# A change to a kernel

A Trainium2 kernel in Tile. Each change is traced through the code before it is run; then its result is given, and at the end why.

## The inputs

The reference program's inputs, by name, type and shape:

~~~text
x: float32 [8, 256, 128]
ctx_512: float32 [8, 1601, 64]
L0_xattn_Wq: float32 [128, 128]
L0_xattn_bq: float32 [128]
L0_xattn_Wk: float32 [64, 128]
L0_xattn_bk: float32 [128]
L0_xattn_Wv: float32 [64, 128]
L0_xattn_bv: float32 [128]
L0_xattn_Wo: float32 [128, 128]
L0_xattn_bo: float32 [128]
L0_ffn_gamma1: float32 [128]
L0_ffn_Wq: float32 [128, 128]
L0_ffn_bq: float32 [128]
L0_ffn_Wdown: float32 [128, 64]
L0_ffn_bdown: float32 [64]
L0_ffn_Wup: float32 [64, 256]
L0_ffn_bup: float32 [256]
L0_ffn_Wo: float32 [128, 128]
L0_ffn_bo: float32 [128]
L0_ffn_gamma2: float32 [128]
L0_ffn_Wg: float32 [128, 8]
L0_ffn_bg: float32 [8]
L0_ffn_We: float32 [8, 128, 128]
L1_xattn_Wq: float32 [128, 1024]
L1_xattn_Wk: float32 [64, 1024]
L1_xattn_Wv: float32 [64, 1024]
L1_xattn_Wo: float32 [1024, 128]
L1_xattn_bo: float32 [128]
L1_ffn_w1: float32 [512, 128]
L1_ffn_conv_w: float32 [512, 1, 3]
L1_ffn_conv_b: float32 [512]
L1_ffn_w2: float32 [128, 512]
L2_xattn_Wq: float32 [128, 128]
L2_xattn_bq: float32 [128]
L2_xattn_Wk: float32 [64, 128]
L2_xattn_bk: float32 [128]
L2_xattn_Wv: float32 [64, 128]
L2_xattn_bv: float32 [128]
L2_ffn_macro_w: float32 [128, 4]
L2_ffn_micro_w: float32 [4, 128, 2]
L2_ffn_gate_w: float32 [8, 128, 256]
L2_ffn_up_w: float32 [8, 128, 256]
L2_ffn_down_w: float32 [8, 256, 128]
L3_xattn_Wq: float32 [128, 128]
L3_xattn_Wkv: float32 [256, 64]
L3_xattn_Wo: float32 [128, 128]
L3_ffn_gate_w: float32 [32, 128]
L3_ffn_gate_bias: float32 [32]
L3_ffn_w_gate: float32 [32, 64, 128]
L3_ffn_w_up: float32 [32, 64, 128]
L3_ffn_w_down: float32 [32, 128, 64]
L3_ffn_sh_gate: float32 [128, 128]
L3_ffn_sh_up: float32 [128, 128]
L3_ffn_sh_down: float32 [128, 128]
~~~

## The kernel

This version passes the check below. Parts that the changes do not touch are left out, as marked.

~~~python
from contextlib import ExitStack, contextmanager
import concourse.bass as bass
import concourse.tile as tile
from concourse import mybir
from concourse.masks import make_identity
from concourse._compat import with_exitstack
F32 = mybir.dt.float32
F32R = mybir.dt.float32r
AF = mybir.ActivationFunctionType
ALU = mybir.AluOpType
AX = mybir.AxisListType
P = 128
D = 128
DC = 64
NB = 8
LQ = 256
QT = LQ // P
LK = 1601
NC = (LK + P - 1) // P
LAST = LK - (NC - 1) * P
MAGIC = 12582912.0
TAKEN = -3.0e38
KW = LK + 1
RING = 4
@with_exitstack
def decoder_kernel(ctx: ExitStack, tc: tile.TileContext, a: dict, out: bass.AP):
    nc = tc.nc
    PS = bass.MemoryType.PSUM
    const = ctx.enter_context(tc.tile_pool(name="const", bufs=1))
# ... lines 30 to 36 left out
    def psum(**bufs):
        with ExitStack() as es:
            for n, k in bufs.items():
                ps[n] = es.enter_context(tc.tile_pool(name=f"ps_{n}", bufs=k, space=PS))
            yield
            ps.clear()
    def pm():
        return ps["m"].tile([P, 512], F32, tag="m", name="pm")
    def po():
        return ps["o"].tile([P, 512], F32, tag="o", name="o")
# ... lines 47 to 66 left out
    ident = const.tile([P, P], F32, name="ident")
# ... lines 68 to 96 left out
    X = []
# ... lines 98 to 102 left out
    wait.append(True)
# ... lines 104 to 130 left out
    b1o = rows("L1_xattn_bo", D)
    w1r = load("L1_ffn_w1", [P, 4, D], a["L1_ffn_w1"].rearrange("(c p) d -> p c d", p=P))
    cw = load("L1_ffn_conv_w", [P, 4, 3], a["L1_ffn_conv_w"].rearrange("(c p) o k -> p c (o k)", p=P))
    cb = const.tile([P, 4, 1], F32, name="conv_b")
    dma(out=cb, in_=a["L1_ffn_conv_b"].rearrange("(c p o) -> p c o", p=P, o=1))
    w2r = load("L1_ffn_w2", [P, 4, P], a["L1_ffn_w2"].rearrange("d (c p) -> d c p", p=P))
# ... lines 137 to 142 left out
    b2v = rows("L2_xattn_bv", D)
# ... lines 144 to 162 left out
    def flip(dst, src):
        m, n = src.shape
        pt = pm()
        nc.tensor.transpose(pt[0:n, 0:m], src, ident[0:m, 0:m])
        nc.scalar.copy(dst, pt[0:n, 0:m])
    def flip_tokens(pool, src, name, gamma=None):
        pt = pm()
        for j in range(QT):
            nc.tensor.transpose(pt[:, j * P:(j + 1) * P], src[:, j, :], ident)
        t = pool.tile([P, LQ], F32, tag=name, name=name)
        if gamma is None:
            nc.vector.tensor_copy(t, pt[:, 0:LQ])
        else:
            nc.vector.tensor_scalar(t, pt[:, 0:LQ], gamma, None, ALU.mult)
        return t
    def layernorm(pool, b):
        st = pool.tile([P, QT, 6], F32, tag="ln_st", name="ln_st")
        mv = pool.tile([P, QT, 2], F32, tag="ln_mv", name="ln_mv")
        rs = pool.tile([P, QT], F32, tag="ln_rs", name="ln_rs")
        y = pool.tile([P, QT, D], F32, tag="ln_y", name="ln_y")
        for j in range(QT):
            nc.vector.bn_stats(st[:, j, :], X[b][:, j, :])
        for j in range(QT):
            nc.vector.bn_aggr(mv[:, j, :], st[:, j, :])
        nc.scalar.activation(rs, mv[:, :, 1], AF.Sqrt, bias=eps_ln, scale=1.0)
        nc.vector.reciprocal(rs, rs)
        for j in range(QT):
            nc.vector.tensor_scalar(y[:, j, :], X[b][:, j, :], mv[:, j, 0:1], rs[:, j:j + 1],
                                    ALU.subtract, ALU.mult)
        return y
    def layernorm_all(pool, bs=range(NB)):
        n = len(bs)
        st = pool.tile([P, n, QT, 6], F32, name=f"la_st{n}")
        mv = pool.tile([P, n, QT, 2], F32, name=f"la_mv{n}")
        rs = pool.tile([P, n, QT], F32, name=f"la_rs{n}")
        for i, b in enumerate(bs):
            for j in range(QT):
                nc.vector.bn_stats(st[:, i, j, :], X[b][:, j, :])
        for i in range(n):
            for j in range(QT):
                nc.vector.bn_aggr(mv[:, i, j, :], st[:, i, j, :])
        nc.scalar.activation(rs, mv[:, :, :, 1], AF.Sqrt, bias=eps_ln, scale=1.0)
        nc.vector.reciprocal(rs, rs)
        return mv[:, :, :, 0], rs
    def normalise(pool, b, mean, rs):
        y = pool.tile([P, QT, D], F32, tag="ln_y", name="ln_y")
        for j in range(QT):
            nc.vector.tensor_scalar(y[:, j, :], X[b][:, j, :], mean[:, j:j + 1], rs[:, j:j + 1],
                                    ALU.subtract, ALU.mult)
        return y
    def normalise_of(pool, b, stats):
        return normalise(pool, b, stats[0][:, b, :], stats[1][:, b, :])
    I32 = mybir.dt.int32
    def guess(pool, x, name):
        r = pool.tile([P, x.shape[-1]], F32, tag=name, name=name)
        i = r.bitcast(I32)
        nc.vector.tensor_scalar(i, x.bitcast(I32), 1, None, ALU.logical_shift_right)
        nc.vector.tensor_scalar(i, i, -1, 0x5f3759df, ALU.mult, ALU.add)
        return r
    def refine(pool, r, x, name, eng=nc.gpsimd):
        t = pool.tile([P, x.shape[-1]], F32, tag=name, name=name)
        for _ in range(3):
            eng.tensor_tensor(t, r, r, ALU.mult)
            eng.tensor_tensor(t, t, x, ALU.mult)
            eng.tensor_scalar(t, t, -0.5, 1.5, ALU.mult, ALU.add)
            eng.tensor_tensor(r, r, t, ALU.mult)
    def moments(pool, b):
        st = pool.tile([P, QT, 6], F32, tag="mo_st", name="mo_st")
        mv = pool.tile([P, QT, 2], F32, tag="mo_mv", name="mo_mv")
        var = pool.tile([P, QT], F32, tag="mo_var", name="mo_var")
        for j in range(QT):
            nc.vector.bn_stats(st[:, j, :], X[b][:, j, :])
        for j in range(QT):
            nc.vector.bn_aggr(mv[:, j, :], st[:, j, :])
        nc.vector.tensor_scalar(var, mv[:, :, 1], 1e-5, None, ALU.add)
        return mv[:, :, 0], var
    def deviation(pool, b):
        mean, var = moments(pool, b)
# ... lines 241 to 253 stand in the diff
            es.enter_context(psum(s=4, t=2, o=1, m=1))
            es.enter_context(tc.manual_schedule())
            A = one.tile([P, n_heads, 2, DC], F32, name="A")
            B = one.tile([P, n_heads, D], F32, name="B")
            ct, v, y, yT, q, own = {}, {}, {}, {}, {}, {}
            def load_batch(b):
                ct[b] = two.tile([P, KW], F32R, tag="ct", name="ct")
                nc.sync.dma_start(out=ct[b].bitcast(F32), in_=ctd[b])
                v[b] = two.tile([P, NC, DC], F32, tag="v", name="v")
                load_context(v[b], b)
            load_batch(0)
# ... lines 265 to 293 stand in the diff
                yT[b] = flip_tokens(two, y[b], "yT")
            def query(b, h):
                pt = pm()
                nc.tensor.matmul(pt[:, 0:LQ], lhsT=A[:, h, :, :].rearrange("p s c -> p (s c)"), rhs=yT[b],
                                 start=True, stop=True)
                hi, lo = q[b, h] = [two.tile([P, LQ], F32R, tag=n, name=n) for n in ("qh", "ql")]
                src = pt[:, 0:LQ]
                if bias is None:
                    return (lambda: nc.scalar.copy(hi, src),
                            lambda: nc.vector.tensor_tensor(lo, src, hi.bitcast(F32), ALU.subtract))
                qb, kb, kb0 = bias
                for j in range(QT):
                    nc.tensor.matmul(pt[:, LQ + j:LQ + j + 1], lhsT=yT[b][:, j * P:(j + 1) * P], rhs=kb,
                                     start=True, stop=True)
                def low():
                    nc.vector.scalar_tensor_tensor(lo, src, qb, hi.bitcast(F32), ALU.add, ALU.subtract)
                    own[b] = two.tile([P, QT], F32, tag="own", name="own")
                    nc.vector.tensor_scalar(own[b], pt[:, LQ:LQ + QT], kb0, None, ALU.add)
                return lambda: nc.scalar.activation(hi, src, AF.Identity, bias=qb, scale=1.0), low
            jobs = [(b, h, j) for b in range(NB) for h in range(n_heads) for j in range(QT)]
            per_b = n_heads * QT
            st, e, ls, tail = {}, {}, {}, {}
            BANK = [(at, min(512, LK - at)) for at in range(0, LK, 512)]
            def scores(n, c):
                b, h, j = jobs[n]
                st[n, c] = ps["s"].tile([P, 512], F32, tag="s", name="st")
                at, w = 512 * c, min(512, KW - 512 * c)
                for i in range(2):
                    nc.tensor.matmul(st[n, c][:, 0:w], lhsT=q[b, h][i][:, j * P:(j + 1) * P],
                                     rhs=ct[b][:, at:at + w], start=(i == 0), stop=(i == 1))
            def maximum(n, c):
                if c == 0:
                    ls[n] = two.tile([P, 12], F32, tag="ls", name="ls", bufs=3)
                nc.vector.tensor_reduce(ls[n][:, c:c + 1], st[n, c][:, 0:BANK[c][1]], AX.X, ALU.max)
# ... lines 328 to 341 left out
            def turn(n, i):
                t = ps["t"].tile([P, 512], F32, tag="t", name="t")
                p = turned[n, i] = two.tile([P, 512], F32, tag="pt", name="pt", bufs=5)
                cs = range(4 * i, min(4 * i + 4, NC))
                m = P if cs[-1] < NC - 1 else LAST
                for c in cs:
                    nc.tensor.transpose(t[0:m, (c - 4 * i) * P:(c - 4 * i + 1) * P], e[n][:, c * P:c * P + m], ident)
                w = P * len(cs)
                (nc.scalar.copy if i < 2 else nc.vector.tensor_copy)(p[0:m, 0:w], t[0:m, 0:w])
            o = {}
            def values(n, cs):
                b, h, j = jobs[n]
                if cs[0] == 0:
                    o[n] = po()
                for c in cs:
                    m = P if c < NC - 1 else LAST
                    half = slice(DC * (c % 2), DC * (c % 2) + DC)
                    nc.tensor.matmul(o[n][half, 0:P], lhsT=v[b][0:m, c, :],
                                     rhs=turned[n, c // 4][0:m, (c % 4) * P:(c % 4 + 1) * P],
                                     start=(c < 2), stop=(c >= NC - 2))
            def sums(n):
                nc.vector.tensor_reduce(ls[n][:, 9:10], ls[n][:, 5:9], AX.X, ALU.add)
                nc.vector.reciprocal(ls[n][:, 9:10], ls[n][:, 9:10])
            def take(n):
                tail[n] = two.tile([P, P], F32, tag="os", name="os")
                nc.scalar.copy(tail[n], o[n][:, 0:P])
# ... lines 368 to 370 left out
            def add(n):
                b, h, j = jobs[n]
                nc.vector.scalar_tensor_tensor(X[b][:, j, :], o[n][:, P:P + D], ls[n][:, 9:10], X[b][:, j, :],
                                               ALU.mult, ALU.add)
            last = len(jobs) - 1
            loads, measures, starts, beside = {}, {}, {}, {}
            for b in range(NB):
# ... lines 378 to 388 stand in the diff
                        load_batch(b)
                    for b in measures.get(n, []):
                        measure(b)
                    for b in starts.get(n, []):
                        start_batch(b)
                        turn_y(b)
            for f in (*query(0, 0), *query(*jobs[2][0:2])):
# ... lines 396 to 400 left out
            for n, (b, h, j) in enumerate(jobs):
                more = n < last
                for k in loads.get(n, []):
                    load_batch(k)
                if more:
# ... lines 406 to 408 left out
                turn(n, 0)
                turn(n, 1)
# ... lines 411 to 413 left out
                for k in measures.get(n, []):
                    measure(k)
                for k in starts.get(n, []):
                    start_batch(k)
                    turn_y(k)
                if j == 1 and n + 3 <= last:
                    for f in query(*jobs[n + 3][0:2]):
                        f()
                if more:
                    exponentials(n + 1)
# ... lines 424 to 439 stand in the diff
        hb = mask.shape[1]
        mk = two.tile([P, hb, DC], F32, tag="mk", name="mk")
        nc.vector.tensor_tensor(mk, wkT[:, None, :].to_broadcast([P, hb, DC]),
                                mask[:, :, None].to_broadcast([P, hb, DC]), ALU.mult)
        pt = pm()
        pv = pt[:, 0:hb * DC].rearrange("p (h c) -> p h c", c=DC)
        nc.tensor.matmul(pt[:, 0:hb * DC], lhsT=wqT, rhs=mk.rearrange("p h c -> p (h c)"), start=True, stop=True)
        for s in range(2):
            nc.vector.tensor_scalar(A[:, h0:h0 + hb, s, :], pv, scale, None, ALU.mult)
        mv = two.tile([P, hb, 2, DC], F32, tag="mv", name="mv")
# ... lines 450 to 452 left out
        pt = po()
# ... lines 454 to 457 left out
    def maps1(one, two, A, B):
        def part(k):
            qk1, ov1 = big["1"]
            wqT = two.tile([P, P], F32, tag="wqT", name="wqT")
            wkT = two.tile([P, DC], F32, tag="wkT", name="wkT")
            wvT = two.tile([P, DC], F32, tag="wvT", name="wvT")
            pt = ps["t"].tile([P, 512], F32, tag="t", name="t")
            nc.tensor.transpose(pt[:, 0:P], qk1[:, k, :], ident)
            nc.tensor.transpose(pt[:, P:P + DC], qk1[0:DC, 8 + k, :], ident[0:DC, 0:DC])
            nc.tensor.transpose(pt[:, P + DC:2 * P], ov1[0:DC, 8 + k, :], ident[0:DC, 0:DC])
            nc.scalar.copy(wqT, pt[:, 0:P])
            nc.scalar.copy(wkT, pt[:, P:P + DC])
            nc.scalar.copy(wvT, pt[:, P + DC:2 * P])
            fold(two, A, B, 2 * k, wqT, wkT, wvT, ov1[:, k, :], heads2, 64 ** -0.5)
        return [lambda k=k: part(k) for k in range(8)]
    def maps2(one, two, A, B):
        def whole():
            wqT, wkT = (two.tile([P, P], F32, tag=n, name=n) for n in ("wqT", "wkT"))
# ... lines 476 to 491 left out
    def narrow(wq, wkT, wvT, wo, bq, bk, bv, bo, first):
        scale = 8 ** -0.5
        with ExitStack() as es:
            one = es.enter_context(tc.tile_pool(name="na1", bufs=1))
            two = es.enter_context(tc.tile_pool(name="na2", bufs=2))
# ... lines 497 to 505 left out
            y, yT, ct, raw, khl, qhl, od, sums, rs, ot, stats = ({} for _ in range(11))
# ... lines 507 to 535 left out
            def make_ct(b, ahead=False):
                nat = {}
                def cut(at, w):
# ... lines 539 to 541 left out
                    dst, src = n[0:m, 0:c1 - c0, :, :], raw[b][0:m, c0:c1, :]
# ... lines 543 to 548 left out
                def turn(at, w):
                    pt = bank()
                    c0 = at // P
                    for c in range(c0, -(-(at + w) // P)):
                        m = P if c < NC - 1 else LAST
                        nc.tensor.transpose(pt[:, c * P - at:c * P - at + m],
                                            nat[at][0:m, c - c0, :, :].rearrange("p s d -> p (s d)").bitcast(F32),
                                            ident[0:m, 0:m])
                    nc.scalar.copy(ct[b][:, at:at + w], pt[:, 0:w])
                    if at + w == LK:
                        nc.scalar.copy(ct[b][:, LK:KW], pt[:, w - 1:w])
                        nc.sync.dma_start(out=ctd[b], in_=ct[b].bitcast(F32))
# ... lines 561 to 583 left out
            def make_y(b, ahead=False):
                mean, rstd = stats[b]
# ... lines 586 to 592 left out
            def turn_y(b):
                pt = bank()
                for j in range(QT):
                    nc.tensor.transpose(pt[:, j * P:(j + 1) * P], y[b][:, j, :], ident)
                yT[b] = one.tile([P, LQ], F32, name="yT")
                nc.scalar.copy(yT[b], pt[:, 0:LQ])
# ... lines 599 to 624 left out
            def place(n, t, spread=False):
                b, i = divmod(n, 4)
                src = slice(32 * i + 16 * t, 32 * i + 16 * t + 16)
# ... lines 628 to 666 left out
            def finish(b):
                def invert(x):
                    if x == 0:
                        rs[b] = one.tile([P, LQ], F32, name="rs")
                        ot[b] = one.tile([P, LQ], F32, name="ot")
                    at = slice(x * P, (x + 1) * P)
# ... lines 673 to 732 left out
            before = []
            steps = (NC + 1) // 2
            more = maxima(1)
            for n in range(units):
# ... lines 737 to 745 left out
                done = 0
                beside = []
# ... lines 748 to 786 left out
                def values(c, e, cell=cell, i=i, v=v, b=b):
# ... lines 788 to 790 left out
                    for g in range(4):
                        h = 4 * i + g
                        at = 2 * D * c + 32 * (h // 2) + 2 * (h % 2)
                        nc.tensor.matmul(cell["o"][32 * g:32 * g + 32, :], lhsT=v[0:m, at:at + 32],
                                         rhs=e[0:m, g, c % 2, :], start=(c == 0), stop=(c == NC - 1))
                    if c == NC - 1:
                        os = two.tile([P, LQ], F32, tag="os", name="os")
                        nc.scalar.copy(os, cell["o"])
                        at = slice(32 * i, 32 * i + 32)
                        nc.sync.dma_start(out=od[b][at, :], in_=os[0:P:4, :])
                        nc.sync.dma_start(out=sums[b][at, :], in_=os[1:P:4, :])
                for p in range(steps):
                    e = two.tile([P, 4, 2, LQ], F32, tag="e", name="e")
                    for t in range(2):
                        score(p, t, e)
                        if before:
                            before.pop(0)()
                        while beside and (beside[0][0] * 2 * steps < 2 * p + t + 1 or p * t == steps - 1):
                            beside.pop(0)[1]()
                        for f in ms[done:due[2 * p + t]]:
                            f()
                        done = due[2 * p + t]
                    before = [lambda c=c, e=e, values=values: values(c, e)
                              for c in range(2 * p, min(2 * p + 2, NC))]
            for f in before + finish(NB - 1):
# ... lines 816 to 823 left out
    def attn3():
        def flipped(i):
            def make(pb, t):
                pt = pb()
                nc.tensor.matmul(pt[:, 0:P], lhsT=w3kv[:, i, :, :].rearrange("p s d -> p (s d)"), rhs=ident,
                                 start=True, stop=True)
                nc.vector.tensor_copy(t, pt[:, 0:P])
            return make
        with tc.tile_pool(name="w3", bufs=1) as p:
            w3qT, w3oT = (p.tile([P, P], F32, name=n) for n in ("w3qT", "w3oT"))
            with psum(m=2):
# ... lines 835 to 841 stand in the diff
        def tile_(name, shape):
            t[name] = p.tile(shape, F32, tag=f"f0_{name}", name=f"f0_{name}")
            return t[name]
        def both(n):
            return [slice(j * n, (j + 1) * n) for j in range(QT)]
        def turn(name):
            pt = t["pt"] = pm()
            for j, to in enumerate(both(P)):
                nc.tensor.transpose(pt[:, to], t[name][:, j, :], ident)
        def tokens_times(name, w, n):
            pt = t["pt"] = pm()
            for at, to in zip(both(P), both(n)):
                nc.tensor.matmul(pt[:, to], lhsT=t[name][:, at], rhs=w, start=True, stop=True)
        def plus(name, n, other):
            nc.vector.tensor_tensor(tile_(name, [P, QT, n]), t["pt"][:, 0:QT * n].rearrange("p (j d) -> p j d", d=n),
                                    other, ALU.add)
# ... lines 858 to 863 left out
        def mean_square():
            nc.vector.tensor_scalar(t["ss"], t["ss"], 1.0 / D, 1e-6, ALU.mult, ALU.add)
            t["rs"] = guess(p, t["ss"], "f0_rs")
        def scaled(name, to):
            refine(p, t["rs"], t["ss"], "f0_nt")
            out = tile_(to, [P, QT, D])
            for j in range(QT):
                nc.gpsimd.tensor_scalar(out[:, j, :], t[name][:, j, :], t["rs"][:, j:j + 1], None, ALU.mult)
        def first_moments():
            t["mean"], t["var"] = moments(p, b)
            t["rv"] = guess(p, t["var"], "f0_rv")
        def evict(name, gamma=None):
            out = tile_(name, [P, LQ])
            nc.scalar.activation(out, t["pt"][:, 0:LQ], AF.Copy if gamma is None else AF.Identity,
                                 scale=1.0 if gamma is None else gamma)
        def down():
            t["pt"] = pm()
            nc.tensor.matmul(t["pt"][0:64, 0:LQ], lhsT=wdn, rhs=t["hT"], start=True, stop=True)
        def down_bias():
            nc.scalar.activation(tile_("dT", [64, LQ]), t["pt"][0:64, 0:LQ], AF.Identity, bias=bdn, scale=1.0)
        def fold_sum(out, pr, n):
            m = pr.shape[1]
            while n > 1:
                n //= 2
                to = out if n == 1 else p.tile([P, 1024], F32, tag=f"f0_half{m * n}", name="half")[:, 0:m * n]
                if n > 1:
                    to = to.rearrange("p (m d) -> p m d", d=n)
                    nc.gpsimd.tensor_tensor(to, pr[:, :, 0:n], pr[:, :, n:2 * n], ALU.add)
                else:
                    nc.gpsimd.tensor_tensor(to, pr[:, :, 0], pr[:, :, 1], ALU.add)
# ... lines 894 to 900 stand in the diff
            flat = pr.rearrange("p (m c) -> p m c", c=shape[3])
            if fast:
                nc.vector.tensor_reduce(out, flat, AX.X, ALU.add)
            else:
                fold_sum(out, flat, shape[3])
        def among_heads():
            att = tile_("att", [P, QT * H, H])
            for j in range(QT):
                qj = t["q"][:, j, :].rearrange("p (h d) -> p h d", d=HD)
                kj = t["kv"][:, j, :].rearrange("p (g s d) -> p g s d", s=2, d=HD)[:, :, 0, :]
                products(att[:, j * H:(j + 1) * H, :].rearrange("p h g -> p (h g)"), j, [P, H, H, HD],
                         qj[:, :, None, :], kj[:, None, :, :])
        def of_values():
            mix = tile_("mix", [P, QT, D])
            for j in range(QT):
                aj = t["att"][:, j * H:(j + 1) * H, :]
                vj = t["kv"][:, j, :].rearrange("p (g s d) -> p s d g", s=2, d=HD)[:, 1, :, :]
                products(mix[:, j, :], j, [P, H, HD, H], aj[:, :, None, :], vj[:, None, :, :])
        def largest(name, n):
            m = t[name].shape[1]
            nc.vector.tensor_reduce(tile_(name + "_m", [P, m]), t[name], AX.X, ALU.max)
# ... lines 922 to 924 left out
        def inverse(name):
            nc.vector.tensor_reduce(t[name + "_m"], t[name], AX.X, ALU.add)
            nc.vector.reciprocal(t[name + "_m"], t[name + "_m"])
        def gates():
            plus("gate", E, rows_of(bfg, E))
            largest("gate", E)
            combine(nc.vector, "gate", E, ALU.subtract)
        def mixture(j, i):
            t["pt"] = pm()
            nc.tensor.matmul(t["pt"], lhsT=t["h2T"][:, j * P:(j + 1) * P],
                             rhs=wfe[:, 4 * i:4 * i + 4, :].rearrange("d e f -> d (e f)"), start=True, stop=True)
        def weigh(j, i):
            for e in range(4):
                nc.vector.scalar_tensor_tensor(X[b][:, j, :], t["pt"][:, e * D:(e + 1) * D],
                                               t["gate"][:, j, 4 * i + e:4 * i + e + 1], X[b][:, j, :],
                                               ALU.mult, ALU.add)
        def y2_done():
            scaled("y2", "h2")
            nc.gpsimd.tensor_tensor(X[b], X[b], t["y2"], ALU.add)
        def exponent(name, s):
            nc.scalar.activation(t[name], t[name], AF.Exp, scale=s)
        steps = {
            0: dict(dve=first_moments, pool=lambda: refine(p, t["rv"], t["var"], "f0_nt")),
            1: dict(dve=lambda: t.update(y=normalise(p, b, t["mean"], t["rv"])), act=lambda: squares("y")),
            2: dict(dve=mean_square, pool=lambda: scaled("y", "h")),
            3: dict(pe=lambda: turn("h"), act=lambda: evict("hT", g1),
                    pool=lambda: nc.gpsimd.tensor_tensor(tile_("yb", [P, QT, D]), t["y"], rows_of(bfo, D), ALU.add)),
            4: dict(pe=lambda: tokens_times("hT", wfq, D), dve=lambda: plus("q", D, rows_of(bfq, D))),
            5: dict(pe=down, act=down_bias),
            6: dict(pe=lambda: tokens_times("dT", wup, 2 * D), dve=lambda: plus("kv", 2 * D, rows_of(bup, 2 * D)),
                    pool=among_heads),
            10: dict(dve=lambda: largest("att", H), pool=lambda: combine(nc.gpsimd, "att", H, ALU.subtract)),
            11: dict(act=lambda: exponent("att", scale)),
            12: dict(dve=lambda: inverse("att"), pool=lambda: (combine(nc.gpsimd, "att", H, ALU.mult), of_values())),
            17: dict(pe=lambda: turn("mix"), act=lambda: evict("mixT")),
            18: dict(pe=lambda: tokens_times("mixT", wfo, D), dve=lambda: plus("y2", D, t["yb"]),
                     act=lambda: squares("y2")),
            19: dict(dve=mean_square, pool=y2_done),
            20: dict(pe=lambda: turn("h2"), act=lambda: evict("h2T", g2)),
            21: dict(pe=lambda: tokens_times("h2T", wfg, E), dve=gates, act=lambda: exponent("gate", 1.0)),
            22: dict(pe=lambda: mixture(0, 0),
                     dve=lambda: (inverse("gate"), combine(nc.vector, "gate", E, ALU.mult), weigh(0, 0))),
        }
# ... lines 968 to 975 stand in the diff
        nc.vector.tensor_scalar(sm[:, 0:1], pt[:, 0:1], 1.0 / (P * 512), 1e-5, ALU.mult, ALU.max)
# ... lines 977 to 1043 stand in the diff
    def first_k(pool, s, n, k, tri):
        big_ = [P, T, n, n]
        mine = s[:, :, :, None].to_broadcast(big_)
        other = s[:, :, None, :].to_broadcast(big_)
        gt = pool.tile(big_, F32, tag=f"gt{n}", name="gt")
        eq = pool.tile(big_, F32, tag=f"eq{n}", name="eq")
        for t in range(T):
# ... lines 1051 to 1057 left out
        m = chosen[0] = pool.tile([P, T, n], F32, tag=f"first{n}", name="first")
        nc.vector.tensor_reduce(m, gt, AX.X, ALU.add)
        nc.vector.tensor_scalar(m, m, float(k), None, ALU.is_lt)
    def route2(pool, s):
# ... lines 1062 to 1064 left out
        nc.vector.reciprocal(r, r)
        nc.vector.tensor_tensor(r, r, macro, ALU.mult)
        sm = pool.tile([P, T, 4], F32, name="sm")
        nc.vector.tensor_tensor(sm, micro[:, :, :, 0], micro[:, :, :, 1], ALU.add)
        nc.vector.tensor_scalar(sm, sm, 1e-9, None, ALU.add)
        nc.vector.reciprocal(sm, sm)
# ... lines 1071 to 1076 left out
        for e in range(2):
            nc.vector.tensor_tensor(cv[:, :, :, e], micro[:, :, :, e], sm, ALU.mult)
            nc.vector.tensor_tensor(cv[:, :, :, e], cv[:, :, :, e], full, ALU.mult)
        yield comb
    def route3(pool, s):
        E, G, W = 32, 8, 4
        sc = pool.tile([P, T, E], F32, name="sc")
# ... lines 1084 to 1112 left out
        sm = pool.tile([P, T], F32, name="sm")
# ... lines 1114 to 1119 left out
    def make_sel(sel, n_e):
        wide = 2048 // n_e
# ... lines 1122 to 1126 left out
    def experts(wr, n_r, route, n_e, wg, wu, wd, sel, shared):
        W = T * P
        LAG = 6
        with ExitStack() as es:
            one = es.enter_context(tc.tile_pool(name="exw", bufs=1))
# ... lines 1132 to 1141 left out
            yT, combT, act, o = {}, {}, {}, {}
            def prepare(k):
                fast = k == 0
# ... lines 1145 to 1148 left out
                var = p.tile([P, T], F32, name="var")
# ... lines 1150 to 1156 left out
                rs = guess(p, var, "ex_rs")
# ... lines 1158 to 1169 left out
                yT[k] = p.tile([P, W], F32, name="yT")
# ... lines 1171 to 1206 left out
            def down(k, c):
                if c == 0:
                    o[k] = po()
                nc.tensor.matmul(o[k], lhsT=chunks[c][2], rhs=act.pop((k, c)), start=(c == 0), stop=(c == nch - 1))
# ... lines 1211 to 1249 left out
    def prepare3():
        raw, turned = {}, {}
        pats = (("gate", "e i h -> (e i) h"), ("up", "e i h -> (e i) h"), ("down", None))
        def fetch(n):
            name, pat = pats[n]
            t = raw[n] = bigtile(f"raw_{name}", tag="pair", bufs=2)
            if pat is None:
                nc.sync.dma_start(out=t.rearrange("h c (e i) -> h (c e) i", e=2),
                                  in_=a[f"L3_ffn_w_{name}"].rearrange("e h i -> h e i"))
            else:
                nc.sync.dma_start(out=t, in_=a[f"L3_ffn_w_{name}"].rearrange(pat).rearrange("(c p) h -> p c h", p=P))
        def turn(n, c):
            if c == 0:
                turned[n] = bigtile(f"T{n}", tag="pair", bufs=2)
            pt = pm()
            for i in range(4):
                nc.tensor.transpose(pt[:, i * P:(i + 1) * P], raw[n][:, c + i, :], ident)
            nc.scalar.copy(turned[n][:, c:c + 4, :].rearrange("p c m -> p (c m)"), pt)
            if c == 12:
                nc.sync.dma_start(out=w3d[n], in_=turned[n])
        def others():
            flip(wr3, wr3r)
            for i in range(3):
                flip(shr[:, i, :], shr[:, i, :])
        def selection():
            t = bigtile("sel3", tag="pair", bufs=2)
            make_sel(t[0:DC], 32)
            nc.sync.dma_start(out=sel3d, in_=t[0:DC])
        parts = []
        for n in range(3):
            parts.append(lambda n=n: fetch(n))
            parts += [lambda n=n, c=c: turn(n, c) for c in range(0, 16, 4)]
        return parts + [others, selection]
    wr3 = const.tile([P, 32], F32, name="L3_routes")
    def select2():
        sel = bigtile("sel2", F32R, tag="pair", bufs=2)
        ones_and_zeros = bigtile("sel2_raw", tag="pair", bufs=2)
        make_sel(ones_and_zeros[0:DC], 8)
        nc.scalar.copy(sel[0:DC], ones_and_zeros[0:DC])
        nc.gpsimd.memset(sel[DC:P].bitcast(F32), 0.0)
        return sel
    def ffn3():
        w = [bigtile(f"w3_{i}") for i in range(3)]
        sel = bigtile("sel3", F32R, tag="pair", bufs=1)
        nc.gpsimd.memset(sel[DC:P].bitcast(F32), 0.0)
        for c in range(0, 16, 4):
            for i in range(2):
                nc.sync.dma_start(out=w[i][:, c:c + 4, :], in_=w3d[i][:, c:c + 4, :])
            if c == 4:
                nc.sync.dma_start(out=sel[0:DC].bitcast(F32), in_=sel3d)
                nc.sync.dma_start(out=w[2], in_=w3d[2])
        experts(wr3, 32, route3, 32, *w, sel, shr)
# ... lines 1302 to 1312 stand in the diff
        ffn3()
    for b in range(NB):
        nc.sync.dma_start(out=out[b].rearrange("(j p) d -> p j d", p=P), in_=X[b])
_OUT = (NB, LQ, D)
def build(shapes):
    import concourse.bacc as _bacc
    nc = _bacc.Bacc("TRN2", target_bir_lowering=False, num_devices=1)
    a = {n: nc.dram_tensor(f"in_{n}", s, F32, kind="ExternalInput").ap() for n, s in shapes.items()}
# ... lines 1321 to 1324 left out
def kernel(**inputs):
    import numpy as _np
    from concourse.bass_utils import run_bass_kernel_spmd as _run
    arrays = {f"in_{n}": _np.ascontiguousarray(v) for n, v in inputs.items()}
    nc = build({n: v.shape for n, v in inputs.items()})
    r = _run(nc, [arrays], core_ids=[0])
    return r.results[0]["out_0"]
~~~

## The check

Each version is built for the chip and then run in the instruction-level simulator with its race detector on. The run must end, and the outputs must be finite and agree with the reference within bounds. A version can fail by a data race, a semaphore race, a deadlock, NaN or inf, wrong values, a read of memory that it has not written, or a refusal by the build. The simulator fills memory that was never written with NaN and refuses most reads of bytes that still belong to an earlier tile. Tile gives a tile its slot at its first write; tiles of one tag take their slots in the order in which the code first writes them, while other ready work may be reordered; a deadlock over slots is found when the kernel is built.

## Change 1, to the kernel above

~~~diff
--- before.py
+++ after.py
@@ -241,13 +241,19 @@
         rs = guess(pool, var, "dv_rs")
         refine(pool, rs, var, "dv_t")
         return mean, rs
+    EARLY, LATE = ("pe", "act0", "dve"), ("act", "pool")
+    def run(steps, names):
+        for name in names:
+            for step in steps:
+                if name in step:
+                    step[name]()
     def split(hi, lo, src):
         nc.scalar.copy(hi, src)
         nc.vector.tensor_tensor(lo, src, hi.bitcast(F32), ALU.subtract)
     def split_biased(hi, lo, src, bias):
         nc.scalar.activation(hi, src, AF.Identity, bias=bias, scale=1.0)
         nc.vector.scalar_tensor_tensor(lo, src, bias, hi.bitcast(F32), ALU.add, ALU.subtract)
-    def wide(n_heads, make_maps, bo, before=None):
+    def wide(n_heads, make_maps, bo, before=None, extra=None):
         with ExitStack() as es:
             one = es.enter_context(tc.tile_pool(name="wi1", bufs=1))
             two = es.enter_context(tc.tile_pool(name="wi2", bufs=2))
@@ -265,29 +271,30 @@
             steps = {}
             if before is not None:
                 bp = es.enter_context(tc.tile_pool(name="before", bufs=1))
-                steps = {b: before(bp, b) for b in range(NB)}
+                steps = {b: before(bp, b) for b in range(1, NB)}
             with tc.tile_pool(name="fold", bufs=2) as fp:
+                if before is not None:
+                    steps[0] = before(bp, 0, fp)
                 bias = None
                 maps = make_maps(one, fp, A, B)
                 if steps:
                     todo = [steps[0][k] for k in sorted(steps[0])]
                     for x, step in enumerate(todo):
-                        for ph in ("pe", "dve", "act", "pool"):
-                            if ph in step:
-                                step[ph]()
+                        run([step], EARLY + LATE)
                         for f in maps[x * len(maps) // len(todo):(x + 1) * len(maps) // len(todo)]:
                             bias = f() or bias
                 else:
                     for f in maps:
                         bias = f() or bias
+            more_steps = extra(es) if extra is not None else {}
+            for n in sorted(more_steps):
+                if n < 0:
+                    run(more_steps[n], EARLY + LATE)
             stats = {}
-            if before is None:
-                everything = layernorm_all(one)
             def measure(b):
-                if before is not None:
-                    stats[b] = deviation(two, b)
+                stats[b] = deviation(two, b)
             def start_batch(b):
-                y[b] = normalise(two, b, *stats[b]) if before is not None else normalise_of(two, b, everything)
+                y[b] = normalise(two, b, *stats[b])
                 if bo is not None:
                     nc.gpsimd.tensor_tensor(X[b], X[b], bo[:, None, :].to_broadcast([P, QT, D]), ALU.add)
             def turn_y(b):
@@ -378,11 +385,13 @@
                 first = b * per_b
                 if b:
                     loads.setdefault(first - max(2, per_b // 2), []).append(b)
-                measures.setdefault(first - 6, []).append(b)
-                starts.setdefault(first - 4, []).append(b)
+                measures.setdefault(first - min(6, 2 + per_b), []).append(b)
+                starts.setdefault(first - min(4, 1 + per_b), []).append(b)
                 if b and steps:
                     for k, step in steps[b].items():
                         beside.setdefault(first - per_b + k, []).append(step)
+            for n, more in more_steps.items():
+                beside.setdefault(n, []).extend(more)
             for n in sorted({*loads, *measures, *starts}):
                 if n < 0:
                     for b in loads.get(n, []):
@@ -424,16 +433,10 @@
                 turn(n, 2)
                 turn(n, 3)
                 sums(n)
-                for ph in ("pe", "dve"):
-                    for step in beside.get(n, []):
-                        if ph in step:
-                            step[ph]()
+                run(beside.get(n, []), EARLY)
                 values(n, range(NC))
                 take(n)
-                for ph in ("act", "pool"):
-                    for step in beside.get(n, []):
-                        if ph in step:
-                            step[ph]()
+                run(beside.get(n, []), LATE)
             project(last)
             add(last)
     def fold(two, A, B, h0, wqT, wkT, wvT, wo, mask, scale):
@@ -835,7 +838,7 @@
                 flip(w3qT, w3q)
                 flip(w3oT, w3o)
             narrow(w3qT, flipped(0), flipped(1), w3oT, None, None, None, None, False)
-    def ffn0(p, b):
+    def ffn0(p, b, fast_pool=None):
         H, HD, E = 16, 8, 8
         scale = HD ** -0.5
         t = {}
@@ -894,7 +897,8 @@
                 pr = to
         def products(out, j, shape, x, y):
             fast = b == 0 and j == 1
-            pr = p.tile([P, H * H * HD], F32, tag=f"f0_pr{fast}", name="pr")
+            pr = (fast_pool if fast else p).tile([P, H * H * HD], F32, tag=f"f0_pr{fast}", name="pr",
+                                                 bufs=1)
             (nc.vector if fast else nc.gpsimd).tensor_tensor(
                 pr.rearrange("p (a b c) -> p a b c", b=shape[2], c=shape[3]), x.to_broadcast(shape), y.to_broadcast(shape),
                 ALU.mult)
@@ -968,8 +972,7 @@
         for k, (j, i) in ((23, (0, 1)), (24, (1, 0)), (25, (1, 1))):
             steps[k] = dict(pe=lambda j=j, i=i: mixture(j, i), dve=lambda j=j, i=i: weigh(j, i))
         return steps
-    def ternary(one, w, name):
-        sm = one.tile([P, 2], F32, tag=name, name=name)
+    def ternary(w, sm, scaled):
         nc.vector.tensor_reduce(sm[:, 0:1], w, AX.X, ALU.add, apply_absolute_value=True)
         pt = pm()
         nc.tensor.matmul(pt[:, 0:1], lhsT=ones, rhs=sm[:, 0:1], start=True, stop=True)
@@ -977,67 +980,136 @@
         nc.vector.reciprocal(sm[:, 1:2], sm[:, 0:1])
         nc.vector.tensor_scalar(w, w, sm[:, 1:2], MAGIC, ALU.mult, ALU.add)
         nc.vector.tensor_scalar(w, w, MAGIC, -1.0, ALU.subtract, ALU.max)
-        nc.vector.tensor_scalar(w, w, 1.0, sm[:, 0:1], ALU.min, ALU.mult)
-    def scales(pool, src, n, name):
-        sc = pool.tile([P, 2, n], F32, tag=name, name=name)
-        nc.vector.tensor_reduce(sc[:, 1, :], src, AX.X, ALU.max, apply_absolute_value=True)
-        nc.vector.tensor_scalar(sc[:, 1, :], sc[:, 1, :], 1e-5, None, ALU.max)
-        nc.vector.reciprocal(sc[:, 0, :], sc[:, 1, :])
-        nc.vector.tensor_scalar(sc[:, 0, :], sc[:, 0, :], 127.0, None, ALU.mult)
-        nc.vector.tensor_scalar(sc[:, 1, :], sc[:, 1, :], 1.0 / 127.0, None, ALU.mult)
-        return sc
-    def ffn1(beside):
-        with ExitStack() as es:
-            one = es.enter_context(tc.tile_pool(name="f1w", bufs=1))
-            p = es.enter_context(tc.tile_pool(name="f1", bufs=2))
-            ternary(one, w1r.rearrange("p c d -> p (c d)"), "sm1")
-            ternary(one, w2r.rearrange("p c d -> p (c d)"), "sm2")
-            w1T = one.tile([P, 4, P], F32, name="w1T")
-            w2T = one.tile([P, 4, D], F32, name="w2T")
+        nc.vector.tensor_scalar(w, w, 1.0, sm[:, 0:1] if scaled else None, ALU.min, *([ALU.mult] if scaled else []))
+    sm12 = const.tile([P, 2, 2], F32, name="sm12")
+    w2T = const.tile([P, 4, D], F32R, name="w2T")
+    magic = const.tile([P, 2], F32, name="magic")
+    nc.vector.memset(magic[:, 0:1], MAGIC)
+    nc.vector.memset(magic[:, 1:2], -MAGIC)
+    def ffn1_weights():
+        t = {}
+        def turn(w):
+            t["pt"] = pm()
             for c in range(4):
-                flip(w1T[:, c, :], w1r[:, c, :])
-                flip(w2T[:, c, :], w2r[:, c, :])
-            for b in range(NB):
-                y = layernorm(p, b)
-                sc = scales(p, y, QT, "sc")
-                for j in range(QT):
-                    nc.vector.tensor_scalar(y[:, j, :], y[:, j, :], sc[:, 0, j:j + 1], MAGIC, ALU.mult, ALU.add)
-                    nc.vector.tensor_scalar(y[:, j, :], y[:, j, :], MAGIC, -128.0, ALU.subtract, ALU.max)
-                    nc.vector.tensor_scalar(y[:, j, :], y[:, j, :], 127.0, sc[:, 1, j:j + 1], ALU.min, ALU.mult)
-                yT = flip_tokens(p, y, "yT")
-                g = p.tile([P, 4, LQ], F32, name="g")
+                nc.tensor.transpose(t["pt"][:, c * P:(c + 1) * P], w[:, c, :], ident)
+        def take(dst):
+            nc.scalar.copy(dst.rearrange("p c d -> p (c d)"), t["pt"])
+        def flat(w):
+            return w.rearrange("p c d -> p (c d)")
+        return [dict(pe=lambda: ternary(flat(w1r), sm12[:, 0, :], True)),
+                dict(pe=lambda: ternary(flat(w2r), sm12[:, 1, :], False)),
+                dict(pe=lambda: turn(w1r), act=lambda: take(w1r)),
+                dict(pe=lambda: turn(w2r), act=lambda: take(w2T))]
+    def ffn1(p, b):
+        t = {}
+        def scales(at, src, half):
+            sc = t["sc"] = p.tile([P, 2, QT], F32, name="f1_sc") if at[0] == 0 else t["sc"]
+            up, dn = (sc[:, i, at[0]:at[-1] + 1] for i in range(2))
+            nc.vector.tensor_reduce(dn, src, AX.X, ALU.max, apply_absolute_value=True)
+            nc.vector.tensor_scalar(dn, dn, 0.5 if half else 1.0, 1e-5, ALU.mult, ALU.max)
+            nc.vector.reciprocal(up, dn)
+            nc.vector.tensor_scalar(up, up, 63.5 if half else 127.0, None, ALU.mult)
+            if half:
+                nc.vector.tensor_scalar(dn, dn, 1.0 / 127.0, sm12[:, 1, 0:1], ALU.mult, ALU.mult)
+            else:
+                nc.vector.tensor_scalar(dn, dn, 1.0 / 127.0, None, ALU.mult)
+        def start():
+            t["mean"], t["var"] = moments(p, b)
+            t["rs"] = guess(p, t["var"], "f1_rs")
+        def norm():
+            refine(p, t["rs"], t["var"], "f1_nt")
+            y = t["y"] = p.tile([P, QT, D], F32, name="f1_y")
+            for j in range(QT):
+                nc.gpsimd.tensor_scalar(y[:, j, :], X[b][:, j, :], t["mean"][:, j:j + 1], t["rs"][:, j:j + 1],
+                                        ALU.subtract, ALU.mult)
+        def quantise():
+            y, sc = t["y"], t["sc"]
+            for j in range(QT):
+                nc.gpsimd.tensor_scalar(y[:, j, :], y[:, j, :], sc[:, 0, j:j + 1], MAGIC, ALU.mult, ALU.add)
+                nc.gpsimd.tensor_scalar(y[:, j, :], y[:, j, :], MAGIC, sc[:, 1, j:j + 1], ALU.subtract, ALU.mult)
+        def turn_y():
+            t["pt"] = pm()
+            for j in range(QT):
+                nc.tensor.transpose(t["pt"][:, j * P:(j + 1) * P], t["y"][:, j, :], ident)
+        def take_y():
+            t["yT"] = p.tile([P, LQ], F32, name="f1_yT")
+            nc.scalar.copy(t["yT"], t["pt"][:, 0:LQ])
+        def up(i):
+            if i == 0:
+                t["h"] = p.tile([P, 4, LQ], F32, name="f1_h")
+            t["pt"] = pm()
+            for x in range(2):
+                nc.tensor.matmul(t["pt"][:, x * LQ:(x + 1) * LQ], lhsT=w1r[:, 2 * i + x, :], rhs=t["yT"],
+                                 start=True, stop=True)
+        def middle(i):
+            for x in range(2):
+                c = 2 * i + x
+                nc.scalar.activation(t["h"][:, c, :], t["pt"][:, x * LQ:(x + 1) * LQ], AF.Identity,
+                                     bias=cb[:, c, :], scale=cw[:, c, 1:2])
+        def sides(i):
+            for x in range(2):
+                c = 2 * i + x
+                h, to = t["pt"][:, x * LQ:(x + 1) * LQ], t["h"][:, c, :]
+                nc.vector.scalar_tensor_tensor(to[:, 1:LQ], h[:, 0:LQ - 1], cw[:, c, 0:1], to[:, 1:LQ],
+                                               ALU.mult, ALU.add)
+                nc.vector.scalar_tensor_tensor(to[:, 0:LQ - 1], h[:, 1:LQ], cw[:, c, 2:3], to[:, 0:LQ - 1],
+                                               ALU.mult, ALU.add)
+        def tanh():
+            t["th"] = p.tile([P, 4, LQ], F32, tag="f1_th", name="f1_th")
+            nc.scalar.activation(t["th"], t["h"], AF.Tanh, scale=0.5)
+        def twice_silu():
+            nc.gpsimd.tensor_scalar(t["th"], t["th"], 1.0, None, ALU.add)
+            nc.gpsimd.tensor_tensor(t["h"], t["th"], t["h"], ALU.mult)
+        def turn_h(j):
+            t["pt"] = pm()
+            for c in range(4):
+                nc.tensor.transpose(t["pt"][:, c * P:(c + 1) * P], t["h"][:, c, j * P:(j + 1) * P], ident)
+        def round_(j):
+            if j == 0:
+                t["r"] = p.tile([P, QT, 512], F32, tag="f1_th", name="f1_r")
+            nc.scalar.activation(t["r"][:, j, :], t["pt"], AF.Identity, bias=magic[:, 0:1], scale=t["sc"][:, 0, j:j + 1])
+        def turn_r(j):
+            t["pt"] = pm()
+            for c in range(4):
+                nc.tensor.transpose(t["pt"][:, c * P:(c + 1) * P], t["r"][:, j, c * P:(c + 1) * P], ident)
+        def take_r(j):
+            if j == 0:
+                t["rT"] = p.tile([P, QT, 512], F32R, name="f1_rT")
+            nc.scalar.activation(t["rT"][:, j, :], t["pt"], AF.Identity, bias=magic[:, 1:2], scale=1.0)
+        def down():
+            t["pt"] = pm()
+            for j in range(QT):
                 for c in range(4):
-                    pt = pm()
-                    h = pt[:, 0:LQ]
-                    nc.tensor.matmul(h, lhsT=w1T[:, c, :], rhs=yT, start=True, stop=True)
-                    t = p.tile([P, LQ], F32, tag="conv", name="conv")
-                    nc.vector.tensor_scalar(t, h, cw[:, c, 1:2], cb[:, c, :], ALU.mult, ALU.add)
-                    nc.vector.scalar_tensor_tensor(t[:, 1:LQ], h[:, 0:LQ - 1], cw[:, c, 0:1], t[:, 1:LQ],
-                                                   ALU.mult, ALU.add)
-                    nc.vector.scalar_tensor_tensor(t[:, 0:LQ - 1], h[:, 1:LQ], cw[:, c, 2:3], t[:, 0:LQ - 1],
-                                                   ALU.mult, ALU.add)
-                    nc.scalar.activation(g[:, c, :], t, AF.Silu)
-                for j in range(QT):
-                    pt = pm()
-                    for c in range(4):
-                        nc.tensor.transpose(pt[:, c * P:(c + 1) * P], g[:, c, j * P:(j + 1) * P], ident)
-                    sc = scales(p, pt.rearrange("p (o m) -> p o m", o=1), 1, "sc2")
-                    r = p.tile([P, 512], F32, name="r")
-                    nc.vector.tensor_scalar(r, pt, sc[:, 0, :], MAGIC, ALU.mult, ALU.add)
-                    nc.vector.tensor_scalar(r, r, MAGIC, -128.0, ALU.subtract, ALU.max)
-                    nc.vector.tensor_scalar(r, r, 127.0, sc[:, 1, :], ALU.min, ALU.mult)
-                    pt = pm()
-                    for c in range(4):
-                        nc.tensor.transpose(pt[:, c * P:(c + 1) * P], r[:, c * P:(c + 1) * P], ident)
-                    rT = p.tile([P, 4, P], F32, name="rT")
-                    nc.scalar.copy(rT.rearrange("p c t -> p (c t)"), pt)
-                    o = po()
-                    for c in range(4):
-                        nc.tensor.matmul(o[:, 0:D], lhsT=rT[:, c, :], rhs=w2T[:, c, :],
-                                         start=(c == 0), stop=(c == 3))
-                    nc.vector.tensor_tensor(X[b][:, j, :], o[:, 0:D], X[b][:, j, :], ALU.add)
-                for f in beside[b * len(beside) // NB:(b + 1) * len(beside) // NB]:
-                    f()
+                    nc.tensor.matmul(t["pt"][:, j * D:(j + 1) * D], lhsT=t["rT"][:, j, c * P:(c + 1) * P],
+                                     rhs=w2T[:, c, :], start=(c == 0), stop=(c == 3))
+        def done():
+            for j in range(QT):
+                nc.vector.scalar_tensor_tensor(X[b][:, j, :], t["pt"][:, j * D:(j + 1) * D], t["sc"][:, 1, j:j + 1],
+                                               X[b][:, j, :], ALU.mult, ALU.add)
+        return [dict(dve=start, pool=norm),
+                dict(dve=lambda: scales((0, 1), t["y"], False), pool=quantise),
+                dict(pe=turn_y, act=take_y),
+                dict(pe=lambda: up(0), act0=lambda: middle(0), dve=lambda: sides(0)),
+                dict(pe=lambda: up(1), act0=lambda: middle(1), dve=lambda: sides(1)),
+                dict(act=tanh, pool=twice_silu),
+                dict(pe=lambda: turn_h(0), dve=lambda: scales((0,), t["pt"], True), act=lambda: round_(0)),
+                dict(pe=lambda: turn_h(1), dve=lambda: scales((1,), t["pt"], True), act=lambda: round_(1)),
+                dict(pe=lambda: turn_r(0), act=lambda: take_r(0)),
+                dict(pe=lambda: turn_r(1), act=lambda: take_r(1)),
+                dict(pe=down, dve=done)]
+    F1_AT = (3, 5, 7, 8, 9, 10, 13, 14, 15, 16, 26)
+    def beside1(es):
+        p = es.enter_context(tc.tile_pool(name="f1", bufs=1))
+        at = {27 + i: [step] for i, step in enumerate(ffn1_weights())}
+        for b in range(NB - 1):
+            for k, step in zip(F1_AT, ffn1(p, b)):
+                at.setdefault(32 * (b + 1) + k, []).append(step)
+        for i, f in enumerate(prepare3()):
+            at.setdefault(200 + 3 * i, []).append(dict(pe=f))
+        return at
+    def beside2(es):
+        p = es.enter_context(tc.tile_pool(name="f1", bufs=1))
+        return {i - 3: [step] for i, step in enumerate(ffn1(p, NB - 1))}
     T = 4
     NBLK = NB // 2
     chosen = [None]
@@ -1302,11 +1374,9 @@
     attn0()
     with tc.tile_pool(name="big", bufs=1) as big["pool"]:
         load12()
-        wide(16, maps1, b1o, ffn0)
-        with psum(s=2, o=2, m=2):
-            ffn1(prepare3())
+        wide(16, maps1, b1o, ffn0, beside1)
         sel2 = select2()
-        wide(1, maps2, b2v)
+        wide(1, maps2, b2v, None, beside2)
         experts(wr2, 12, route2, 8, *big["2"], sel2, None)
     attn3()
     with tc.tile_pool(name="big3", bufs=1) as big["pool"]:
~~~

### Trace

1. The diff, hunk by hunk.
   - `EARLY`, `LATE` and `run` are new: phases are the outer loop and steps the inner loop.
   - `wide` gains `extra`. `before(bp, 0, fp)` moves batch 0's fast product tile into the fold pool. Negative-numbered extra steps run before the loop, and `layernorm_all` is no longer used there.
   - `measures` and `starts` use `min(6, 2 + per_b)` and `min(4, 1 + per_b)`. Extra steps are appended to `beside`.
   - The loop calls `run(..., EARLY)` before `values`/`take` and `run(..., LATE)` after them.
   - `products` gets `fast_pool` and `bufs=1`.
   - `ternary` takes `sm` and `scaled`. New const tiles are `sm12`, `w2T` (F32R) and `magic`.
   - `ffn1` becomes a list of 11 steps on pool "f1" (bufs=1) and on PSUM tag "m". `beside1` and `beside2` place them.
   - The main sequence loses `psum(s=2, o=2, m=2)` and the standalone ffn1.

2. Schedule of the second `wide`. There `per_b` = 2, so batch b is measured at 2b-4, started at 2b-3 and loaded at 2b-2. Batch 0 gives -4 and -3; batch 1 gives -2 and -1, all before `query(*jobs[2][0:2])`, which is batch 1. In the loop n=1 starts batch 2 and then queries jobs[4], which is batch 2. The last, b=7, is measured at 10 and started at 11, and n=11 queries jobs[14]. `beside2` runs ffn1 of batch 7 at -3..7, so its `done` at 7 precedes the measure at 10. This closes.

3. Does ffn1 in the first `wide` read a finished X? Job 32b+31 is the last of batch b, and ffn1 of b starts at 32(b+1)+3. The call of `add` is in left-out lines 411 to 413; two further iterations lie between. The last step for b=6 is at 224+26=250, below 256, so every step is reached. The weight steps at 27 to 30 precede the first use of `w1r` at 32+8=40.

4. Arithmetic of the new ffn1. `twice_silu` leaves (1+tanh(x/2))·x, twice SiLU. `scales` with `half` takes 0.5 of the maximum, so `up` = 63.5/max(SiLU), which on 2·SiLU gives 127·SiLU/max. `dn` is max/127 times `sm12[:, 1, 0:1]`, and w2 is left unscaled by `ternary(..., False)`. The dropped clips are harmless because the magnitude is at most 127. `round_` adds MAGIC in one fused step, as the Trainium skill's ScalarE page states for scale and bias; `take_r` subtracts it. The integers fit F32R. `sides` has one PSUM tensor input and one SBUF input, which the PSUM page allows. Values agree.

5. Single-buffer SBUF tiles of "f1". `f1_th` carries `th` and then `r`, both 1024 floats. `th` is last read at k=10 by `twice_silu`, and `r` is written at k=13. `f1_sc` is allocated twice per batch; the first is last read by `quantise` at k=5 and the second first written at k=13. No cross-order there.
   In `turn(w1r)`/`take(w1r)` the in-place write follows the transposes that read it. `pr` for the fast case lives in `fp`, and all of steps[0] run inside that `with`. GpSimd operands in `norm`, `quantise` and `twice_silu` are all SBUF.

6. PSUM tag "m" in `wide`: `psum(s=4, t=2, o=1, m=1)`, eight banks, with a single slot for `pm()`. Steps hold `t["pt"]` from the "pe" phase until "dve" or "act". Can two steps with a `pm()` tile share one n?
   ffn0 sits at k = 0..6, 10..12, 17..25 of batches 0..6. ffn1 sits at 3, 5, 7, 8, 9, 10, 13..16, 26.
   - At 3 and 5 the ffn1 steps have no "pe".
   - At 10 neither one uses `pm()`.
   - 7..9, 13..16 and 26 are free of ffn0.
   - The weights at 27..30 are alone.
   So ffn0 and ffn1 never clash.

7. The third tenant is `prepare3`, at `200 + 3 * i`. It has 17 parts: 200, 203, ..., 248. Each third of five parts is one `fetch` and four `turn`. Each `turn` calls `pm()`, transposes four times and does `nc.scalar.copy`, all under the key "pe".
   - i=0, n=200: `fetch(0)` is DMA only, beside ffn1 `up(0)`. No clash.
   - i=1, n=203: `turn(0, 0)` beside ffn0 k=11, an exponent on SBUF. No clash.
   - i=2, n=206: `turn(0, 4)`. For ffn1 of b=5, 192+14=206 is `pe=turn_h(1)`, `dve=scales((1,), ...)`, `act=round_(1)`. Both want "m".

8. The order at n=206. `at` gets the ffn1 step first; `prepare3` is appended by `setdefault(...).append`, and `extend` keeps that order. `run(beside[206], EARLY)` does every "pe" first:
   - PE: four transposes into tile M1 (`t["pt"]` of `turn_h(1)`).
   - PE: four transposes into M2 (prepare3's `pt`).
   - ACT: `nc.scalar.copy(turned[n]..., pt)` reads M2.
   - DVE: `scales` reads M1.
   - PE `values`, ACT `take`.
   - ACT: `round_(1)` reads M1.
   M2 needs the only "m" slot at its first write, so it waits for all readers of M1, `round_(1)` included. `round_(1)` stands behind the copy of M2 on ACT, and that copy waits for the M2 transposes. The ring is: PE transposes into M2 → ACT `round_(1)` → ACT copy of M2 → PE transposes into M2.

9. Could reordering dissolve it? If `round_(1)` moved ahead of the copy, the ring would open, since it needs only M1 and `scales`. But the body runs under `tc.manual_schedule()`, whose name says the written order is the schedule, and the ScalarE queue itself is strict FIFO by the Trainium skill's TensorE page. In the written order nothing opens it. The internals of that context are not printed, which leaves some doubt.

10. Further places with the same shape.
   - n=209: ffn0 k=17 `turn("mix")` with ACT `evict`, beside `turn(0, 8)`.
   - n=212: ffn0 k=20 `turn("h2")` with `evict`, beside `turn(0, 12)`.
   - n=239: ffn1 k=15 `turn_r(0)`/`take_r(0)`, beside `turn(2, 8)`.
   - n=218 (`down`) and n=233 (`up(1)`) also overlap. There the old tile's readers are DVE `done`, or ACT `middle` and DVE `sides`. At 233 `middle` is again behind the ACT copy; at 218 only DVE reads, so per-engine order alone closes no ring.
   Before the change `prepare3` ran in ffn1 with two "m" slots and between finished batches, so its `pm()` never met a held one.

11. Space. "f1" adds about 15 KiB per partition beside wi1, wi2 and "before", and 8 KiB of the fast product moves into "fold". The sizes of `big` and the other pools are in left-out lines, so no total can be formed. A refusal for space is possible but not shown.

12. Ranking: the slot ring at n=206 follows from printed lines in the written order, and the build finds slot deadlocks. A space refusal remains unproven, and values, reads of stale bytes and operands closed in steps 2 to 5. The forecast is a deadlock on the single "m" slot between `turn_h(1)` and prepare3's `turn(0, 4)`.

Verdict before the run: it deadlocks (chance of passing: 17 in 100).

### Result

The version deadlocked.

~~~text
DeadlockException: Deadlock detected!
Tile pm_27974 (needed by I-27975, InstMatmult from kernel.py::1338) is waiting for a slot of tag 'm' of pool 'ps_m' (bufs=1); all of that tag's slots are held by pm_27969.
If the tiles on a line above must be live at the same time, raise bufs= for their tag or give some of them another tag.
  line 1399, in kernel: nc = build({n: v.shape for n, v in inputs.items()})
  line 1392, in build: with tile.TileContext(nc) as tc:
~~~

## Trying a fix

Steps 7 and 8 already found this fault. Line 1338 is the transpose in the `turn` of `prepare3`; numbers 27969 to 27975 fit four transposes into `turn_h(1)`'s tile, then pm_27974. A repair can issue that tile's readers first, which also mends step 10's places.

~~~diff
--- before.py
+++ after.py
@@ -1106,5 +1106,5 @@
                 at.setdefault(32 * (b + 1) + k, []).append(step)
         for i, f in enumerate(prepare3()):
-            at.setdefault(200 + 3 * i, []).append(dict(pe=f))
+            at.setdefault(200 + 3 * i, []).append(dict(pool=f))
         return at
     def beside2(es):
~~~

The key "pool" is the last phase of `LATE`, so at 206, 209, 212, 218, 233 and 239 every "dve", "act0" and "act" reader of the held tile is issued before `prepare3` calls `pm()`. Its own copy follows at once, so nothing is held into the next job. No tile or byte is added. The remaining risk is a fault hidden so far: slots of "pair" through left-out allocations, space, or the second `wide`. Chance of passing: 73 in 100.

The patched version passed the check.

The run confirms that the patched version builds and agrees with the reference, so the ring at job 206 is gone and the left-out "pair" allocations, the space and the second `wide` hid no fault; it was not run on a chip. The patch cures the fault for the check. The `prepare3` parts keep their jobs; within a job they now come after `values(n, range(NC))`, `take(n)` and the phases of the other entries. The other clashes were not tested alone; the printed code shows no further place to mend.

## Why change 1 failed

The rule, from code and message: with `m=1`, no reader of one step's `pm()` tile may stand, on its engine, behind an instruction that waits, directly or through another engine's queue, for the next step's tile. At 206 `round_(1)` stands behind two of these: the copy, and `take(n)`, whose `values` are behind the second tile's transposes on PE. Before the change `psum(s=2, o=2, m=2)` gave two slots, and `ffn1` called `f()` only after a batch's own tiles had been read.

On a chip. The build stops while the instructions are being ordered, so no program exists and nothing reaches a chip.

The trace in hindsight. The forecast was right. Step 8 decided it: it wrote out the phase order at n=206 and found the ACT copy ahead of `round_(1)`. Step 3's "two further iterations lie between" is loose: between job 32b+31 and 32b+35 lie three, 32b+32 to 32b+34; its finding is unaffected, though it rested on the left-out call of `add`. Step 9 guessed from the name of `manual_schedule` that written order holds; the result bears that out for this ring. Step 11 left space open; the patched version keeps the same pools and passes, so they fit. The further rings in step 10, at 209, 212, 233 and 239, were not run alone; the patched version has none, because each part now follows the readers of those steps.

To carry over. When work from several sources is merged into shared step slots under a manual order, list every index where two entries take a tile of a one-slot tag, and check that no reader of the first entry's tile waits, in its own queue or through another engine's, for the first write of the second entry's tile.
